# A change to a kernel

A Trainium2 kernel in Tile for eight cores. Each change is traced through the code before it is run; then its result is given, and at the end why.

## The inputs

From the reference program:

~~~python
kernel_name = 'mk_perceiver_d1_seqx_r4_191c13'
~~~

The reference program's inputs, by name, type and shape, before any split over the cores:

~~~text
x: bfloat16 [128, 32, 1024]
ctx_1024: bfloat16 [128, 257, 256]
mask_SxS2_ff0: bfloat16 [32, 257]
L0_attn_Lambda_ri: bfloat16 [64, 2]
L0_attn_p_ri: bfloat16 [64, 2]
L0_attn_q_ri: bfloat16 [64, 2]
L0_attn_Vc_ri: bfloat16 [64, 64, 2]
L0_attn_Ct_ri: bfloat16 [1, 64, 2]
L0_attn_Bp: bfloat16 [64, 1]
L0_attn_D: bfloat16 [1]
L0_attn_log_step: bfloat16 [1]
L0_ffn_A_w: bfloat16 [512, 1024]
L0_ffn_B_w: bfloat16 [1024, 512]
L0_ffn_Wq_w: bfloat16 [16, 1024]
L0_ffn_keys: bfloat16 [64, 16]
~~~

## The kernel

This version passes the check below. Parts that the changes do not touch are left out, as marked.

~~~python
import numpy as np
import ml_dtypes
import concourse.bass as bass
import concourse.tile as tile
from concourse import mybir
from concourse.kernels.custom_comms.operand import DstId, get_peer_info, remote_transfer
from concourse.libnrt import PhysicalAddress
A = mybir.AluOpType
F = mybir.ActivationFunctionType
AX = mybir.AxisListType
f32 = mybir.dt.float32
bf16 = mybir.dt.bfloat16
PSUM = bass.MemoryType.PSUM
NB = 16
NT = 4
EPS = 1e-5
def input_shard_spec():
    c = ("core_a", "core_b", "hbm")
    return {"x": (c, None, None), "ctx_1024": (c, None, None)}
def _consts():
    p = np.arange(128)
    ident = np.eye(128)
# ... lines 23 to 25 left out
    for bi in range(4):
# ... lines 27 to 50 left out
def kernel(tc, ins, outs):
    nc = tc.nc
    V, S, T, G = nc.vector, nc.scalar, nc.tensor, nc.gpsimd
# ... lines 54 to 57 left out
    cf_d = nc.inline_tensor(cf_np, name="const_f")
    from contextlib import ExitStack
    with ExitStack() as es:
        sb1 = es.enter_context(tc.tile_pool(name="sb1", bufs=1))
        sb2 = es.enter_context(tc.tile_pool(name="sb2", bufs=2))
        sb3 = es.enter_context(tc.tile_pool(name="sb3", bufs=3))
        psc = es.enter_context(tc.tile_pool(name="psc", bufs=2, space=PSUM))
        pmm = es.enter_context(tc.tile_pool(name="pmm", bufs=1, space=PSUM))
        pff = es.enter_context(tc.tile_pool(name="pff", bufs=1, space=PSUM))
        p1 = es.enter_context(tc.tile_pool(name="p1", bufs=1, space=PSUM))
        dr = es.enter_context(tc.tile_pool(name="dr", bufs=1, space=bass.MemoryType.DRAM))
        every = sb1.tile([128, 7, NT, 1024], bf16, name="every")
        xf = x[:, :, :].flatten_outer_dims()
        xt = [sb1.tile([128, 1024], bf16, name=f"x{t}") for t in range(NT)]
        cn = []
        def load_ctx(t, parts, extra=None):
            c = sb1.tile([128, 4, 2, 256], bf16, name=f"ctx{t}", tag="cx", bufs=3)
            cn.append(c)
            n = 4 // parts
            for i in range(parts):
                nc.sync.dma_start(
                    out=c[:, i * n:(i + 1) * n].rearrange("p b c f -> p b (c f)"),
                    in_=ctx[t * 4 + i * n:t * 4 + (i + 1) * n, 0:256, :].rearrange("b (p c) f -> p b (c f)", c=2))
                if extra is not None and i == 0:
                    nc.sync.dma_start(out=extra[:], in_=mask[:, :].unsqueeze(0).broadcast_to([4, 32, 257]))
        prm_b = sb1.tile([64, 6], bf16, name="prm_b")
        lam_b = sb1.tile([64, 2], bf16, name="lam_b")
        vc_b = sb1.tile([64, 64, 2], bf16, name="vc_b")
        bp_b = sb1.tile([64, 64], bf16, name="bp_b")
        ls_b = sb1.tile([64, 1], bf16, name="ls_b")
        d_b = sb1.tile([1, 1], bf16, name="d_b")
        cb = sb1.tile([128, 768], bf16, name="cb")
        cf = sb1.tile([128, 1672], f32, name="cf")
        warm = sb1.tile([1, 1], f32, name="warm")
        V.memset(warm[:], 0.0)
        v256 = sb1.tile([32, NT, 33], bf16, name="v256")
        V.memset(v256[:], 1.0)
        ctl = sb1.tile([NB, 256], bf16, name="ctl")
        nc.scalar.dma_start(out=xt[0][:, 512:1024], in_=xf[0:128, 512:1024])
        S.activation(warm[:], warm[:], F.Exp)
        nhalf = sb1.tile([128, 1], f32, name="nhalf")
        V.memset(nhalf[:], -0.5)
        mrep = sb1.tile([128, 257], bf16, name="mrep")
# ... lines 101 to 112 left out
        def load_v256(eng, t):
            eng.dma_start(
                out=v256[:, t, 0:32],
                in_=ctx[t * 4:t * 4 + 4, 256, :].rearrange("b (g d) -> b g d", d=32))
        load_v256(nc.gpsimd, 0)
        ident = cb[:, 0:128]
# ... lines 119 to 121 left out
        a_n = sb1.tile([128, 4, 1024], bf16, name="a_n")
        b_n = sb1.tile([128, 8, 512], bf16, name="b_n")
        wq = sb1.tile([16, 1024], bf16, name="wq")
        ky = sb1.tile([64, 16], bf16, name="ky")
# ... lines 126 to 138 left out
        v33 = [sb1.tile([128, 4, 2, 8, 33], bf16, name=f"v33_{t}") for t in range(2)]
        for t in range(2):
            V.memset(v33[t][:, :, :, :, 32:33], 1.0)
        ones = sb1.tile([128, 1], bf16, name="ones")
        V.memset(ones[:], 1.0)
        mz = sb1.tile([128, 32], bf16, name="mz")
        V.memset(mz[:], 0.0)
        mrows = [sb1.tile([128, 128], bf16, name=f"mrow{i}") for i in range(2)]
        for m in mrows:
            V.memset(m[:], 0.0)
        crow = sb1.tile([128, 1024], bf16, name="crow")
        V.memset(crow[:], 0.0)
        k256 = sb1.tile([128, 2, NB], bf16, name="k256")
        def tail_keys():
            V.tensor_copy(mz[0:32, :], mrep[0:32, 256:257].broadcast_to([32, 32]))
            ptl = p1.tile([128, 2, NB], bf16, name="ptl", tag="tr")
            for h in range(2):
                T.transpose(ptl[:, h], ctl[:, h * 128:(h + 1) * 128], ident[0:NB, 0:NB])
            V.tensor_copy(k256[:], ptl[:])
        kd = sb1.tile([128, NT, 4, 2, 32], bf16, name="kd")
        vd = sb1.tile([32, 2, 4, 8, 33], bf16, name="vd")
        def tails_k(t):
            for h in range(2):
                (V if t == 0 else G).tensor_tensor(
                    kd[:, t, :, h, :], indk[:, :, h, :],
                    k256[:, h, t * 4:t * 4 + 4].unsqueeze(2).broadcast_to([128, 4, 32]), A.mult)
        def tails_v(t):
            G.tensor_tensor(
                vd[:, t % 2].rearrange("p b g e -> p (b g) e"),
                ident[0:32, 0:32].unsqueeze(2).broadcast_to([32, 32, 33]),
                v256[:, t, :].unsqueeze(1).broadcast_to([32, 32, 33]), A.mult)
        def rstd_of(mv, name, scale=1.0):
            ve = sb3.tile([128, 2], f32, name=name, tag="rstd")
            if scale == 1.0:
                V.tensor_scalar(ve[:, 0:1], mv[:, 1:2], EPS, None, A.add)
            else:
                V.tensor_scalar(ve[:, 0:1], mv[:, 1:2], EPS, scale, A.add, A.mult)
            G.tensor_tensor(ve[:, 1:2], ve[:, 0:1], nhalf[:], A.pow)
            return ve[:, 1:2]
        def stats(src, name):
            st = sb3.tile([128, 2, 6], f32, name=name + "s", tag="bst")
            for i in range(2):
                V.bn_stats(st[:, i], src[:, i * 512:(i + 1) * 512])
            mv = sb3.tile([128, 2], f32, name=name + "m", tag="bmv")
            V.bn_aggr(mv[:], st[:])
            return mv
        rcs = sb1.tile([128, 16, 8], f32, name="rcs")
        xp, qT, et, kT, ex, an, x1T = {}, {}, {}, {}, {}, {}, {}
        qs = {}
        def q_stats(t):
            mv = stats(xt[t], f"q{t}")
            rs = rstd_of(mv, f"qr{t}", 32.0)
            xp[t] = sb2.tile([128, 2, 4, 4, 32], bf16, name="xp", bufs=3)
            for h in range(2):
                (V if t == 0 else G).tensor_copy(xp[t][:, h], xt[t][:, h * 512:(h + 1) * 512].rearrange("p (g r d) -> p r g d", g=4, r=4))
            qs[t] = (mv, rs)
        def q_norm(t):
            mv, rs = qs[t]
            qn = sb2.tile([128, 1024], bf16, name="qn", bufs=1)
            V.tensor_scalar(qn[:], xp[t][:].rearrange("p h r g d -> p (h r g d)"), mv[:, 0:1], rs, A.subtract, A.mult)
            qs[t] = qn
        def q_trans(t):
            pq = p1.tile([128, 2, 4, 128], bf16, name="pq", tag="tr")
            qv = qs[t][:].rearrange("p (h r k) -> p h r k", h=2, r=4)
            for h in range(2):
                for r in range(4):
                    T.transpose(pq[:, h, r], qv[:, h, r], ident)
            qT[t] = sb2.tile([128, 2, 4, 128], bf16, name="qT")
            V.tensor_copy(qT[t][:], pq[:])
        def q_tail(t, safe=False):
            pe = p1.tile([32, 128], f32, name="pe", tag="tr")
# ... lines 210 to 218 left out
            et[t] = sb2.tile([32, 128], bf16, name="et")
            S.activation(et[t][:], pe[:], F.Exp)
        def keys(i):
            t, bi = divmod(i, 4)
            pk = p1.tile([128, 2, 256], bf16, name="pk", tag="tr")
            for h in range(2):
                for c in range(2):
                    T.transpose(pk[:, h, c * 128:(c + 1) * 128], cn[t][:, bi, c, h * 128:(h + 1) * 128], ident)
            kT[i] = sb2.tile([128, 2, 256], bf16, name="kT", bufs=3)
            V.tensor_copy(kT[i][:], pk[:])
        def vals(i):
            t, bi = divmod(i, 4)
            G.tensor_copy(v33[t % 2][:, bi, :, :, 0:32], cn[t][:, bi].rearrange("p c (g d) -> p c g d", d=32))
        pss = {}
        def scores(i, safe=False):
            t, bi = divmod(i, 4)
            ps = [psc.tile([128, 2, 2, 2, 128], f32, name="ps") for _ in range(2)]
# ... lines 236 to 256 left out
        def expo(i, gp):
            e = sb3.tile([128, 2, 2, 2, 128], bf16, name="e", bufs=4)
            S.activation(e[:], pss[i][gp][:], F.Exp)
            ex[i, gp] = e
        nmT = {}
        place = select = None
        def max_setup():
            nonlocal place, select
            place = sb1.tile([8, 56], bf16, name="place")
            V.memset(place[:], 0.0)
            V.tensor_copy(place[:, 24:32], ident[0:8, 0:8])
            select = sb1.tile([128, 8, 128], bf16, name="select", tag="s4a")
            V.tensor_copy(select[:], ident[:, 0:8].unsqueeze(2).broadcast_to([128, 8, 128]))
        def maxes(i):
            t, bi = divmod(i, 4)
            qb = sb1.tile([128, 2, 4, 32], bf16, name="qb", tag="s4b")
            V.tensor_copy(qb[:], qT[t][:, :, :, bi * 32:bi * 32 + 32])
            m8 = sb1.tile([128, 8], f32, name="m8", tag="s4c")
            for h in range(2):
                for g in range(4):
                    lo = 32 * g
                    pm = p1.tile([128, 257], f32, name="pmax", tag="pv")
# ... lines 279 to 289 left out
            mb = sb1.tile([128, 8], bf16, name="m8b", tag="s4d")
            V.tensor_scalar(mb[:], m8[:], -1.0, None, A.mult)
            pt = p1.tile([8, 128], bf16, name="pmt", tag="tr")
            T.transpose(pt[:], mb[:], ident)
            nmT[i] = sb1.tile([128, 128], bf16, name=f"nmT{bi}", tag=f"nmT{bi}")
# ... lines 295 to 297 left out
        def values(i, gp):
            t, bi = divmod(i, 4)
            if gp == 0:
                pv = pvs[i] = p1.tile([128, 8, 33], f32, name="pv", tag="pv")
# ... lines 302 to 314 left out
            an[i] = sb1.tile([128, 8, 32], bf16, name=f"an{bi}", tag=f"an{bi}", bufs=2)
            V.tensor_tensor(an[i][:], pv[:, :, 0:32], rc.unsqueeze(2).broadcast_to([128, 8, 32]), A.mult)
        toep = sb1.tile([128, 1024], bf16, name="toep")
        def s4_gen():
# ... lines 319 to 323 left out
            eye2 = sb1.tile([64, 128], f32, name="eye2")
            G.tensor_copy(eye2[:].rearrange("p (c j) -> p c j", c=2),
                          ident[0:64, 0:64].unsqueeze(1).broadcast_to([64, 2, 64]))
            w = sb1.tile([64, 128], f32, name="s4w")
            G.tensor_tensor(w[:].rearrange("p (c j) -> p c j", c=2),
                            vc_b[:].rearrange("p j c -> p c j"),
                            bp_b[:].unsqueeze(1).broadcast_to([64, 2, 64]), A.mult)
            X = sb1.tile([64, 2, 2], f32, name="s4X")
            Y = sb1.tile([64, 2, 2], f32, name="s4Y")
# ... lines 333 to 335 left out
            prm = sb1.tile([64, 20], f32, name="prm")
            t1 = sb1.tile([64, 2, 2, 2], f32, name="s4t1")
            t2 = sb1.tile([64, 2, 2, 2], f32, name="s4t2")
# ... lines 339 to 349 left out
            ex = sb1.tile([64, 1], f32, name="s4ex")
# ... lines 351 to 353 left out
            kpad = dr.tile([1, 1536], bf16, name="kpad")
            nc.sync.dma_start(out=kpad[:, 0:512], in_=crow[1:2, 0:512])
            pp = pmm.tile([128, 19], f32, name="pp", tag="mm")
            T.matmul(pp[:], lhsT=eye2[:], rhs=prm[:, 0:19], start=True, stop=True)
            pm = sb1.tile([128, 19], f32, name="pm")
            V.tensor_copy(pm[:], pp[:])
            a = sb1.tile([128, 512], f32, name="s4a")
            b = sb1.tile([128, 512], f32, name="s4b")
            c = sb1.tile([128, 512], f32, name="s4c")
            d = sb1.tile([128, 512], f32, name="s4d")
# ... lines 364 to 371 left out
            ts = sb1.tile([128, 8, 8], f32, name="s4ts")
            pt = [pmm.tile([128, 4, 8], f32, name="pt0", tag="mm"), pff.tile([128, 4, 8], f32, name="pt1", tag="ff")]
            def recip(q):
                cols = slice(q * 128, (q + 1) * 128)
                V.reciprocal(c[:, cols], d[:, cols])
                G.tensor_tensor(a[:, cols], a[:, cols], c[:, cols], A.mult)
                G.tensor_tensor(b[:, cols], b[:, cols], c[:, cols], A.mult)
            def fold(q):
                for ab, part in ((a, slice(0, 8)), (b, slice(8, 16))):
                    for h in range(2):
                        lo = 64 * h
                        T.matmul(pt[h][:, q, :], lhsT=ab[lo:lo + 64, q * 128:(q + 1) * 128], rhs=pm[lo:lo + 64, part],
                                 start=(q == 0 and ab is a), stop=(q == 3 and ab is b), skip_group_check=True)
# ... lines 385 to 399 left out
            z = sb1.tile([128, 12, 8], f32, name="s4z")
            ar = sb1.tile([128, 2, 8], f32, name="s4ar")
            def tx(i):
                return ts[:, :, 2 * i:2 * i + 2].rearrange("p o c -> p c o")
            def both(v):
                return v.unsqueeze(1).broadcast_to([128, 2, 8])
            def m(o, p, q, op=A.mult):
                G.tensor_tensor(o, p, q, op)
# ... lines 408 to 423 left out
            pb = sb1.tile([128, 16, 16], f32, name="s4pb")
# ... lines 425 to 427 left out
            bs = sb1.tile([128, 16], f32, name="s4bs")
            V.tensor_reduce(bs[:], pb[:], AX.X, A.add)
            pkk = pmm.tile([128, 8], f32, name="pkk", tag="mm")
            T.matmul(pkk[:], lhsT=dc, rhs=bs[:, 0:8], start=True, stop=False)
            T.matmul(pkk[:], lhsT=ds, rhs=bs[:, 8:16], start=False, stop=True)
            ks = sb1.tile([128, 8], f32, name="ks")
            V.tensor_copy(ks[:], pkk[:])
            V.tensor_tensor(ks[0:1, 0:1], ks[0:1, 0:1], d_b[:], A.add)
            kb = sb1.tile([128, 8], bf16, name="kb")
# ... lines 437 to 439 left out
            hank = sb1.tile([128, 1024], bf16, name="hank", tag="s4d")
# ... lines 441 to 443 left out
            cs = sb1.tile([128, 4, 8], f32, name="cs")
# ... lines 445 to 449 left out
            pc = pmm.tile([128, 1], f32, name="pc", tag="mm")
            T.matmul(pc[:], lhsT=tri, rhs=cs[:, 3, 7:8], start=True, stop=True)
            cr = sb1.tile([128, 1], f32, name="cr")
            V.tensor_copy(cr[:], pc[:])
            crb = sb1.tile([128, 8], bf16, name="crb")
            V.tensor_scalar(crb[:], cs[:, 3], cr[:], None, A.add)
            nc.sync.dma_start(out=crow[0:1, :].rearrange("a (p e) -> a p e", e=8), in_=crb[:])
            for h in range(2):
                ph = (p1 if h else pmm).tile([128, 512], f32, name="ph", tag="tr" if h else "mm")
                T.matmul(ph[:], lhsT=flip, rhs=hank[:, h * 512:(h + 1) * 512], start=True, stop=True)
                (S.copy if h else V.tensor_copy)(toep[:, h * 512:(h + 1) * 512], ph[:])
        def conv(po, lhs, h, last=True, part=None):
            n = 0 if part != 1 else 1
            for hh in range(h + 1) if part is None else (part,):
                for r in range(4):
                    off = 512 * (h - hh) - 32 * r
                    if off >= 0:
                        o, w = po[:, :], toep[:, off:off + 512]
                    else:
                        o, w = po[:, -off:512], toep[:, 0:512 + off]
                    T.matmul(o, lhsT=lhs(hh, r), rhs=w, start=(n == 0), stop=(last and hh == h and r == 3),
                             skip_group_check=True)
                    n += 1
        aT = sb1.tile([128, 8, 512], bf16, name="aT")
        bT = sb1.tile([128, 4, 1024], bf16, name="bT")
        wT = sb1.tile([128, 8, 64], bf16, name="wT")
        def weights_gen():
            ac = a_n
            am = sb1.tile([128, 8], f32, name="am")
            def centre(j):
                S.activation(aT[:, 2 * j:2 * j + 2, :].rearrange("p a b -> p (a b)"), a_n[:, j], F.Copy, scale=-1.0 / 1024, accum_out=am[:, j:j + 1])
            def b_part(j):
                pw = pff.tile([128, 8, 128], bf16, name="pw2", tag="ff")
                for i in range(8):
                    T.transpose(pw[:, i], b_n[:, i, j * 128:(j + 1) * 128], ident)
                V.tensor_scalar(bT[:, j, :], pw[:].rearrange("p j n -> p (j n)"), 2.0, None, A.mult)
            def shift(j):
                V.tensor_scalar(ac[:, j], a_n[:, j], am[:, j:j + 1], None, A.add)
            def a_part(m2, copy):
                pw = pff.tile([128, 2, 4, 128], bf16, name="pw", tag="ff")
                for i in range(2):
                    for j in range(4):
                        T.transpose(pw[:, i, j], ac[:, j, (m2 * 2 + i) * 128:(m2 * 2 + i + 1) * 128], ident)
                copy(aT[:, m2 * 2:m2 * 2 + 2, :], pw[:].rearrange("p i j n -> p i (j n)"))
# ... lines 494 to 522 left out
            pk = pff.tile([16, 64], bf16, name="pkey", tag="ff")
            T.transpose(pk[:], ky[:], ident[0:64, 0:64])
            kyT = sb1.tile([16, 64], bf16, name="kyT")
# ... lines 526 to 529 left out
            pw = pff.tile([128, 8, 64], f32, name="pwt", tag="ff")
# ... lines 531 to 540 left out
        x2s, st2s = {}, {}
        def rest1(t):
            x1 = sb2.tile([128, 2, 4, 128], bf16, name="x1T")
            xv = xp[t][:].rearrange("p h r g d -> p h r (g d)")
            for h in range(2):
                px = pmm.tile([128, 4, 128], f32, name="px", tag="mm")
# ... lines 547 to 556 left out
            x1s = sb2.tile([128, 1024], bf16, name="x1s", bufs=2)
            st = sb3.tile([128, 2, 6], f32, name="c_st", tag="bst")
            for h in range(2):
                pi = pmm.tile([128, 512], f32, name="pi", tag="mm")
# ... lines 561 to 568 left out
            mv = sb3.tile([128, 2], f32, name="c_mv", tag="bmv")
            V.bn_aggr(mv[:], st[:])
            mb = sb2.tile([128, 1], bf16, name="mb")
# ... lines 572 to 574 left out
            x2 = x2s[t] = sb2.tile([128, 1024], bf16, name="x2", bufs=2)
            st2 = sb3.tile([128, 2, 6], f32, name="f_st", tag="bst2", bufs=2)
            for h in range(2):
                p = pmm.tile([128, 512], f32, name="po", tag="mm")
# ... lines 579 to 586 left out
                V.scalar_tensor_tensor(x2[:, h * 512:(h + 1) * 512], p[:], rs, x1s[:, h * 512:(h + 1) * 512],
                                       A.mult, A.add)
                V.bn_stats(st2[:, h], x2[:, h * 512:(h + 1) * 512])
                if h == 0:
                    yield
            st2s[t] = st2
        def rest1_last(t):
            x1 = sb2.tile([128, 2, 4, 128], bf16, name="x1T")
            xv = xp[t][:].rearrange("p h r g d -> p h r (g d)")
            px = psc.tile([128, 2, 4, 128], f32, name="pxl", tag="ps")
            for h in range(2):
                for r in range(4):
                    T.matmul(px[:, h, r, :], lhsT=xv[:, h, r], rhs=ident, start=(r == 0), stop=False,
                             skip_group_check=True)
                for bi in range(4):
                    T.matmul(px[:, h, :, bi * 32:bi * 32 + 32],
                             lhsT=an[4 * t + bi][:, h * 4:h * 4 + 4, :],
                             rhs=ident.rearrange("p (r s) -> p r s", r=4), start=False, stop=(bi == 3),
                             skip_group_check=True)
                (V.tensor_copy if h else S.copy)(x1[:, h], px[:, h])
            yield
            x1s = sb2.tile([128, 1024], bf16, name="x1s", bufs=2)
            st = sb3.tile([128, 2, 6], f32, name="c_st", tag="bst")
            pi = psc.tile([128, 2, 512], f32, name="pil", tag="ps")
            for h in range(2):
                pv_ = pi[:, h].rearrange("p (g r d) -> p r g d", g=4, r=4)
                for r in range(4):
                    T.matmul(pv_[:, r], lhsT=x1[:, h, r, :], rhs=ident.rearrange("p (g d) -> p g d", g=4),
                             start=(r == 0), stop=(r == 3), skip_group_check=True)
                S.copy(x1s[:, h * 512:(h + 1) * 512], pi[:, h])
                V.bn_stats(st[:, h], x1s[:, h * 512:(h + 1) * 512])
            mv = sb3.tile([128, 2], f32, name="c_mv", tag="bmv")
            V.bn_aggr(mv[:], st[:])
            mb = sb2.tile([128, 1], bf16, name="mb")
            V.tensor_scalar(mb[:], mv[:, 0:1], -1.0, None, A.mult)
            rs = rstd_of(mv, f"cr{t}")
            yield
            po = psc.tile([128, 2, 512], f32, name="pol", tag="ps")
            conv(po[:, 0], lambda hh, r: x1[:, hh, r, :], 0, last=False, part=0)
            yield
            conv(po[:, 1], lambda hh, r: x1[:, hh, r, :], 1, last=False, part=0)
            yield
            conv(po[:, 1], lambda hh, r: x1[:, hh, r, :], 1, last=False, part=1)
            mean_row(t, mb)
            yield
            x2 = x2s[t] = sb2.tile([128, 1024], bf16, name="x2", bufs=2)
            st2 = sb3.tile([128, 2, 6], f32, name="f_st", tag="bst2", bufs=2)
            for h in range(2):
                T.matmul(po[:, h], lhsT=mrows[t % 2][:], rhs=crow[:, h * 512:(h + 1) * 512], start=False, stop=True,
                         skip_group_check=True)
            for h in range(2):
                V.scalar_tensor_tensor(x2[:, h * 512:(h + 1) * 512], po[:, h], rs, x1s[:, h * 512:(h + 1) * 512],
                                       A.mult, A.add)
            st2s[t] = st2
        def rest2_last(t, send, store):
            x2 = x2s[t]
            u2T = sb2.tile([128, 8, 128], bf16, name="u2T", bufs=1)
            pu = psc.tile([128, 2, 8, 128], bf16, name="pul", tag="ps")
            psr = pmm.tile([128, 64], f32, name="psrl", tag="mm")
            pz = pff.tile([128, 512], f32, name="pz", tag="ff")
            for h in range(2):
                for m in range(4 * h, 4 * h + 4):
                    T.transpose(pu[:, h, m % 4], x2[:, m * 128:(m + 1) * 128], ident)
                (V.tensor_copy if h else S.copy)(u2T[:, 4 * h:4 * h + 4], pu[:, h, 0:4])
            for h in range(2):
                V.bn_stats(st2s[t][:, h], x2[:, h * 512:(h + 1) * 512])
            for h in range(2):
                for m in range(4 * h, 4 * h + 4):
                    T.matmul(psr[:], lhsT=u2T[:, m], rhs=wT[:, m], start=(m == 0), stop=(m == 7))
            mv2 = sb3.tile([128, 2], f32, name="f_mv", tag="bmv2", bufs=2)
            V.bn_aggr(mv2[:], st2s[t][:])
            rs2 = rstd_of(mv2, f"fr{t}")
            s0 = sb2.tile([128, 64], f32, name="s0")
            S.copy(s0[:], psr[:])
            r8, gt, scale = gate(s0, rs2)
            for m in range(8):
                T.matmul(pz[:], lhsT=u2T[:, m], rhs=aT[:, m], start=(m == 0), stop=(m == 7))
            pf = psc.tile([128, 2, 512], f32, name="pfl", tag="ps")
            T.matmul(pf[:, 1], lhsT=ident, rhs=x2[:, 512:1024], start=True, stop=False, skip_group_check=True)
            zg = sb2.tile([128, 64, 8], bf16, name="zg")
            zf = zg[:].rearrange("p e k -> p (e k)")
            zT = sb2.tile([128, 4, 128], bf16, name="zT")
            pzv = pz[:].rearrange("p (e k) -> p e k", k=8)
            for q in range(2):
                e = slice(32 * q, 32 * q + 32)
                V.scalar_tensor_tensor(zg[:, e], pzv[:, e], scale,
                                       gt[:, e].unsqueeze(2).broadcast_to([128, 32, 8]), A.mult, A.mult)
            for q in range(2):
                pzt = p1.tile([128, 2, 128], bf16, name="pztl", tag="pv" if q else "tr")
                for n in range(2):
                    T.transpose(pzt[:, n], zf[:, (2 * q + n) * 128:(2 * q + n + 1) * 128], ident)
                (V.tensor_copy if q else S.copy)(zT[:, 2 * q:2 * q + 2], pzt[:])
            o = sb2.tile([128, 1024], bf16, name="o")
            for n in range(2):
                for h in range(2):
                    T.matmul(pf[:, h], lhsT=zT[:, n], rhs=bT[:, n, h * 512:(h + 1) * 512], start=(n == 0 and h == 0),
                             stop=False, skip_group_check=True)
            for h in range(2):
                for n in range(2, 4):
                    T.matmul(pf[:, h], lhsT=zT[:, n], rhs=bT[:, n, h * 512:(h + 1) * 512], start=False,
                             stop=(n == 3), skip_group_check=True)
            V.tensor_tensor(o[:, 0:512], pf[:, 0], x2[:, 0:512], A.add)
            send(t, o, 0, NT - 1)
            S.copy(o[:, 512:1024], pf[:, 1])
            send(t, o, 1, NT)
            store()
        def mean_row(t, mb):
            pm_ = p1.tile([1, 128], f32, name="pmean", tag="tr")
            T.matmul(pm_[:], lhsT=mb[:], rhs=ident, start=True, stop=True)
            V.tensor_copy(mrows[t % 2][0:1, :], pm_[:])
        def gate(s0, rs2):
            r8 = sb2.tile([128, 16], f32, name="r8")
            s1 = sb2.tile([128, 64], f32, name="s1")
            s2 = sb2.tile([128, 64], f32, name="s2")
            nm = sb2.tile([128, 4], f32, name="nm")
            V.max(r8[:, 0:8], s0[:])
            V.scalar_tensor_tensor(nm[:, 0:1], r8[:, 0:1], -1.0, rs2, A.mult, A.mult)
            eg = sb2.tile([128, 64], f32, name="eg")
            S.activation(eg[:], s0[:], F.Exp, bias=nm[:, 0:1], scale=rs2)
            V.match_replace(s1[:], r8[:, 0:8], s0[:], -3e38)
            V.max(r8[:, 8:16], s1[:])
            V.match_replace(s2[:], r8[:, 8:16], s1[:], -3e38)
            gt = sb2.tile([128, 64], f32, name="gt")
            V.scalar_tensor_tensor(gt[:], s2[:], -3e38, eg[:], A.is_le, A.mult, accum_out=nm[:, 1:2])
            V.reciprocal(nm[:, 2:3], nm[:, 1:2])
            V.tensor_tensor(nm[:, 3:4], nm[:, 2:3], rs2, A.mult)
            return r8, gt, nm[:, 3:4]
        def rest2(t, send):
            x2 = x2s[t]
            u2T = sb2.tile([128, 8, 128], bf16, name="u2T", bufs=1)
            pu = pff.tile([128, 8, 128], bf16, name="pu", tag="ff")
            for m in range(8):
                T.transpose(pu[:, m], x2[:, m * 128:(m + 1) * 128], ident)
            S.copy(u2T[:, 0:4], pu[:, 0:4])
            V.tensor_copy(u2T[:, 4:8], pu[:, 4:8])
            mv2 = sb3.tile([128, 2], f32, name="f_mv", tag="bmv2", bufs=2)
            V.bn_aggr(mv2[:], st2s[t][:])
            rs2 = rstd_of(mv2, f"fr{t}")
            yield
            psr = pff.tile([128, 64], f32, name="psr", tag="ff")
            for m in range(8):
                T.matmul(psr[:], lhsT=u2T[:, m], rhs=wT[:, m], start=(m == 0), stop=(m == 7))
            s0 = sb2.tile([128, 64], f32, name="s0")
            V.tensor_copy(s0[:], psr[:])
            yield
            r8, gt, scale = gate(s0, rs2)
            pz = pff.tile([128, 512], f32, name="pz", tag="ff")
            for m in range(4):
                T.matmul(pz[:], lhsT=u2T[:, m], rhs=aT[:, m], start=(m == 0), stop=False)
            yield
            for m in range(4, 8):
                T.matmul(pz[:], lhsT=u2T[:, m], rhs=aT[:, m], start=False, stop=(m == 7))
            zg = sb2.tile([128, 64, 8], bf16, name="zg")
            V.scalar_tensor_tensor(zg[:], pz[:].rearrange("p (e k) -> p e k", k=8), scale,
                                   gt[:].unsqueeze(2).broadcast_to([128, 64, 8]), A.mult, A.mult)
            yield
            zf = zg[:].rearrange("p e k -> p (e k)")
            pzt = pff.tile([128, 4, 128], bf16, name="pzt", tag="ff")
            for n in range(4):
                T.transpose(pzt[:, n], zf[:, n * 128:(n + 1) * 128], ident)
            zT = sb2.tile([128, 4, 128], bf16, name="zT")
            V.tensor_copy(zT[:], pzt[:])
            yield
            o = sb2.tile([128, 1024], bf16, name="o")
            for h in range(2):
                pf = pff.tile([128, 512], f32, name="pf", tag="ff")
                for n in range(4):
                    T.matmul(pf[:], lhsT=zT[:, n], rhs=bT[:, n, h * 512:(h + 1) * 512], start=(n == 0), stop=(n == 3))
                V.tensor_tensor(o[:, h * 512:(h + 1) * 512], pf[:], x2[:, h * 512:(h + 1) * 512], A.add)
                yield
            send(t, o, slice(0, 2), t)
        of = out[:, :, :].flatten_outer_dims().rearrange("(r t p) (h f) -> t p r h f", r=8, p=128, h=2)
        late = []
        total = []
        flags = sb1.tile([128, 8, 1], f32, name="flags")
        redo = nc.dram_tensor("redo", [8, 128, NT * 1024], bf16, kind="Internal")
# ... lines 763 to 766 left out
        with tc.collective(replica_groups=[list(range(8))], shared_outs=[every[:], flags[:], redo[:]], sems=NT + 3) as cc, \
                tc.manual_schedule():
            def send(t, o, h, k):
                cols = slice(0, 1024) if isinstance(h, slice) else slice(h * 512, (h + 1) * 512)
                pat = of[t].rearrange("p r h f -> p r (h f)")[:, :, cols]
                if k == 0:
                    cc.wait_entry_barrier(synchronizes=[every[:]])
                for arm in tc.SwitchCoreId([mybir.EngineType.Pool], n=128):
                    rank = arm.logical % 8
                    base = arm.logical - rank
                    if rank:
                        peer = get_peer_info(arm.pa, phys[base])
                        cc.remote_dma_fused([remote_transfer(
                            dst_ids=[DstId(rid=phys[base].rid, pnc=phys[base].pnc)],
                            dma_engine_mask=peer.peer_dma_mask, remote_sem=cc.sems[k].sem,
                            src=o[:, cols], dst=every[:, rank - 1, t, cols])])
                late.append((k, pat, o[:, cols], every[:, :, t, cols]))
            def store():
                while late:
                    k, pat, own, got = late.pop(0)
                    for arm in tc.SwitchCoreId([mybir.EngineType.Pool, mybir.EngineType.SP], n=128):
                        if arm.logical % 8 == 0:
                            inc = sum(get_peer_info(phys[arm.logical + q], arm.pa).peer_dma_mask.bit_count()
                                      for q in range(1, 8))
                            cc.wait_inc(cc.sems[k], inc, acquire=[got])
                            nc.sync.dma_start(out=pat[:, 0], in_=own)
                            nc.sync.dma_start(out=pat[:, 1:8], in_=got)
            def nxt(it):
                return next(it, None)
            s4 = s4_gen()
# ... lines 797 to 805 left out
            def s4_step(i, p):
                if (i, p) in s4_at:
                    nxt(s4)
            for i in range(17):
# ... lines 810 to 857 left out
                if bi == (1 if t else 0) and t + 1 < NT:
                    q_stats(t + 1)
                if bi == 2 and 0 < t < NT - 1:
                    q_trans(t + 1)
                if bi == 3 and t + 1 < NT:
                    tails_k(t + 1)
                    tails_v(t + 1)
                if bi == 2:
                    store()
            ra = rest1_last(3)
            nxt(ra)
            nxt(r1)
            nxt(ra)
            nxt(r2)
            r2 = rest2(2, send)
            nxt(r2)
            nxt(ra)
            nxt(ra)
            nxt(r2)
            nxt(ra)
            c1 = sb1.tile([128, 128], f32, name="c1", tag="s4a")
            c2 = sb1.tile([128, 128], f32, name="c2", tag="s4b")
            bad = sb1.tile([128, 2], f32, name="bad")
            rf = rcs[:].rearrange("p i g -> p (i g)")
            V.tensor_scalar(c1[:], rf, 1e-15, None, A.is_ge)
            V.scalar_tensor_tensor(c2[:], rf, 1e15, c1[:], A.is_le, A.mult, accum_out=bad[:, 0:1])
            V.tensor_scalar(bad[:, 0:1], bad[:, 0:1], -1.0, 128.0, A.mult, A.add)
            on = sb1.tile([128, 128], f32, name="on", tag="s4c")
            G.memset(on[:], 1.0)
            nxt(r2)
            nxt(ra)
            nxt(r2)
            nxt(r2)
            pb = p1.tile([128, 1], f32, name="pbad", tag="tr")
            T.matmul(pb[:], lhsT=on[:], rhs=bad[:, 0:1], start=True, stop=True)
            V.tensor_copy(bad[:, 1:2], pb[:])
            nxt(r2)
            nxt(r2)
            nxt(r2)
            store()
            inc = cc.remote_dma_broadcast_einops(flags[:], bad[:, 1:2], remote_sem=cc.sems[NT + 1],
                                                 repeat="R p f -> S p R f")
            cc.wait_inc(cc.sems[NT + 1], inc, acquire=[flags[:]])
            rest2_last(3, send, store)
            fm = sb1.tile([128, 1], f32, name="fm")
            V.tensor_reduce(fm[:], flags[:].rearrange("p r f -> p (r f)"), AX.X, A.max)
            fi = sb1.tile([128, 1], mybir.dt.int32, name="fi")
            V.tensor_copy(fi[:], fm[:])
            anybad = nc.values_load(fi[0:1, 0:1], min_val=0, max_val=16384)
            with tc.If(anybad > 0):
                max_setup()
                del cn[:]
                for t in range(NT):
                    load_ctx(t, 1)
                    q_stats(t)
# ... lines 913 to 930 left out
                    def resend(t, o, h, k):
                        return cc.remote_dma_broadcast_einops(
                            redo[:, :, t * 1024:(t + 1) * 1024], o[:], remote_sem=cc.sems[NT + 2],
                            repeat="R p f -> S R p f")
# ... lines 935 to 937 left out
                    total.append(resend(*o_t[0]))
                cc.wait_inc(cc.sems[NT + 2], sum(total), acquire=[redo[:, :, :]])
                for t in range(NT):
                    nc.sync.dma_start(out=of[t].rearrange("p r h f -> p r (h f)"),
                                      in_=redo[:, :, t * 1024:(t + 1) * 1024].rearrange("r p f -> p r f"))
~~~

## The check

Each version is built for the chip and then run in the instruction-level simulator with its race detector on. The run must end, and the outputs must be finite and agree with the reference within bounds. A version can fail by a data race, a semaphore race, a deadlock, NaN or inf, wrong values, a read of memory that it has not written, or a refusal by the build. The simulator fills memory that was never written with NaN and refuses most reads of bytes that still belong to an earlier tile. Tile gives a tile its slot at its first write; tiles of one tag take their slots in the order in which the code first writes them, while other ready work may be reordered; a deadlock over slots is found when the kernel is built.

## Change 1, to the kernel above

~~~diff
--- before.py
+++ after.py
@@ -61,11 +61,13 @@
         sb1 = es.enter_context(tc.tile_pool(name="sb1", bufs=1))
         sb2 = es.enter_context(tc.tile_pool(name="sb2", bufs=2))
         sb3 = es.enter_context(tc.tile_pool(name="sb3", bufs=3))
-        psc = es.enter_context(tc.tile_pool(name="psc", bufs=2, space=PSUM))
         pmm = es.enter_context(tc.tile_pool(name="pmm", bufs=1, space=PSUM))
         pff = es.enter_context(tc.tile_pool(name="pff", bufs=1, space=PSUM))
         p1 = es.enter_context(tc.tile_pool(name="p1", bufs=1, space=PSUM))
         dr = es.enter_context(tc.tile_pool(name="dr", bufs=1, space=bass.MemoryType.DRAM))
+        banks = es.enter_context(ExitStack())
+        psc = banks.enter_context(tc.tile_pool(name="psc", bufs=2, space=PSUM))
+        pq4 = None
         every = sb1.tile([128, 7, NT, 1024], bf16, name="every")
         xf = x[:, :, :].flatten_outer_dims()
         xt = [sb1.tile([128, 1024], bf16, name=f"x{t}") for t in range(NT)]
@@ -321,7 +323,7 @@
             ec = cf[:, 1032:1288].rearrange("p (o i) -> p o i", o=16)
             dc, ds = cf[:, 1288:1416], cf[:, 1416:1544]
             tri = cf[:, 1544:1672]
-            eye2 = sb1.tile([64, 128], f32, name="eye2")
+            eye2 = sb1.tile([64, 128], f32, name="eye2", tag="s4d")
             G.tensor_copy(eye2[:].rearrange("p (c j) -> p c j", c=2),
                           ident[0:64, 0:64].unsqueeze(1).broadcast_to([64, 2, 64]))
             w = sb1.tile([64, 128], f32, name="s4w")
@@ -593,27 +595,28 @@
         def rest1_last(t):
             x1 = sb2.tile([128, 2, 4, 128], bf16, name="x1T")
             xv = xp[t][:].rearrange("p h r g d -> p h r (g d)")
-            px = psc.tile([128, 2, 4, 128], f32, name="pxl", tag="ps")
-            for h in range(2):
+            for h in range(2):
+                px = pq4.tile([128, 4, 128], f32, name="pxl", tag="qb" if h else "qa")
                 for r in range(4):
-                    T.matmul(px[:, h, r, :], lhsT=xv[:, h, r], rhs=ident, start=(r == 0), stop=False,
+                    T.matmul(px[:, r, :], lhsT=xv[:, h, r], rhs=ident, start=(r == 0), stop=False,
                              skip_group_check=True)
                 for bi in range(4):
-                    T.matmul(px[:, h, :, bi * 32:bi * 32 + 32],
+                    T.matmul(px[:, :, bi * 32:bi * 32 + 32],
                              lhsT=an[4 * t + bi][:, h * 4:h * 4 + 4, :],
                              rhs=ident.rearrange("p (r s) -> p r s", r=4), start=False, stop=(bi == 3),
                              skip_group_check=True)
-                (V.tensor_copy if h else S.copy)(x1[:, h], px[:, h])
+                (V.tensor_copy if h else S.copy)(x1[:, h], px[:])
             yield
             x1s = sb2.tile([128, 1024], bf16, name="x1s", bufs=2)
             st = sb3.tile([128, 2, 6], f32, name="c_st", tag="bst")
-            pi = psc.tile([128, 2, 512], f32, name="pil", tag="ps")
-            for h in range(2):
-                pv_ = pi[:, h].rearrange("p (g r d) -> p r g d", g=4, r=4)
+            for h in range(2):
+                pi = pq4.tile([128, 512], f32, name="pil", tag="qd" if h else "qc")
+                pv_ = pi[:].rearrange("p (g r d) -> p r g d", g=4, r=4)
                 for r in range(4):
                     T.matmul(pv_[:, r], lhsT=x1[:, h, r, :], rhs=ident.rearrange("p (g d) -> p g d", g=4),
                              start=(r == 0), stop=(r == 3), skip_group_check=True)
-                S.copy(x1s[:, h * 512:(h + 1) * 512], pi[:, h])
+                S.copy(x1s[:, h * 512:(h + 1) * 512], pi[:])
+            for h in range(2):
                 V.bn_stats(st[:, h], x1s[:, h * 512:(h + 1) * 512])
             mv = sb3.tile([128, 2], f32, name="c_mv", tag="bmv")
             V.bn_aggr(mv[:], st[:])
@@ -621,48 +624,51 @@
             V.tensor_scalar(mb[:], mv[:, 0:1], -1.0, None, A.mult)
             rs = rstd_of(mv, f"cr{t}")
             yield
-            po = psc.tile([128, 2, 512], f32, name="pol", tag="ps")
-            conv(po[:, 0], lambda hh, r: x1[:, hh, r, :], 0, last=False, part=0)
-            yield
-            conv(po[:, 1], lambda hh, r: x1[:, hh, r, :], 1, last=False, part=0)
-            yield
-            conv(po[:, 1], lambda hh, r: x1[:, hh, r, :], 1, last=False, part=1)
-            mean_row(t, mb)
+            po = [pq4.tile([128, 512], f32, name="pol", tag=q) for q in ("qa", "qb")]
+            conv(po[0][:], lambda hh, r: x1[:, hh, r, :], 0, last=False, part=0)
+            yield
+            conv(po[1][:], lambda hh, r: x1[:, hh, r, :], 1, last=False, part=0)
+            yield
+            mean_row(t, mb, S.copy)
+            conv(po[1][:], lambda hh, r: x1[:, hh, r, :], 1, last=False, part=1)
             yield
             x2 = x2s[t] = sb2.tile([128, 1024], bf16, name="x2", bufs=2)
-            st2 = sb3.tile([128, 2, 6], f32, name="f_st", tag="bst2", bufs=2)
-            for h in range(2):
-                T.matmul(po[:, h], lhsT=mrows[t % 2][:], rhs=crow[:, h * 512:(h + 1) * 512], start=False, stop=True,
+            for h in range(2):
+                T.matmul(po[h][:], lhsT=mrows[t % 2][:], rhs=crow[:, h * 512:(h + 1) * 512], start=False, stop=True,
                          skip_group_check=True)
             for h in range(2):
-                V.scalar_tensor_tensor(x2[:, h * 512:(h + 1) * 512], po[:, h], rs, x1s[:, h * 512:(h + 1) * 512],
+                V.scalar_tensor_tensor(x2[:, h * 512:(h + 1) * 512], po[h][:], rs, x1s[:, h * 512:(h + 1) * 512],
                                        A.mult, A.add)
-            st2s[t] = st2
-        def rest2_last(t, send, store):
+        def rest2_end(t, send, bank):
             x2 = x2s[t]
-            u2T = sb2.tile([128, 8, 128], bf16, name="u2T", bufs=1)
-            pu = psc.tile([128, 2, 8, 128], bf16, name="pul", tag="ps")
-            psr = pmm.tile([128, 64], f32, name="psrl", tag="mm")
-            pz = pff.tile([128, 512], f32, name="pz", tag="ff")
-            for h in range(2):
-                for m in range(4 * h, 4 * h + 4):
-                    T.transpose(pu[:, h, m % 4], x2[:, m * 128:(m + 1) * 128], ident)
-                (V.tensor_copy if h else S.copy)(u2T[:, 4 * h:4 * h + 4], pu[:, h, 0:4])
-            for h in range(2):
-                V.bn_stats(st2s[t][:, h], x2[:, h * 512:(h + 1) * 512])
-            for h in range(2):
-                for m in range(4 * h, 4 * h + 4):
-                    T.matmul(psr[:], lhsT=u2T[:, m], rhs=wT[:, m], start=(m == 0), stop=(m == 7))
-            mv2 = sb3.tile([128, 2], f32, name="f_mv", tag="bmv2", bufs=2)
-            V.bn_aggr(mv2[:], st2s[t][:])
-            rs2 = rstd_of(mv2, f"fr{t}")
+            half = [slice(0, 512), slice(512, 1024)]
+            u2T = sb2.tile([128, 8, 128], bf16, name="u2T", bufs=2)
+            for h in range(2):
+                pu = bank["pu"][h]([128, 4, 128], bf16, name="pul")
+                for m in range(4):
+                    T.transpose(pu[:, m], x2[:, (4 * h + m) * 128:(4 * h + m + 1) * 128], ident)
+                S.copy(u2T[:, 4 * h:4 * h + 4], pu[:])
+            yield
+            psr = bank["psr"]([128, 64], f32, name="psrl")
+            for m in range(8):
+                T.matmul(psr[:], lhsT=u2T[:, m], rhs=wT[:, m], start=(m == 0), stop=(m == 7))
             s0 = sb2.tile([128, 64], f32, name="s0")
             S.copy(s0[:], psr[:])
+            st2 = st2s.get(t)
+            if st2 is None:
+                st2 = sb3.tile([128, 2, 6], f32, name="f_st", tag="bst2", bufs=2)
+                for h in range(2):
+                    V.bn_stats(st2[:, h], x2[:, half[h]])
+            mv2 = sb3.tile([128, 2], f32, name="f_mv", tag="bmv2", bufs=2)
+            V.bn_aggr(mv2[:], st2[:])
+            rs2 = rstd_of(mv2, f"fr{t}")
+            yield
             r8, gt, scale = gate(s0, rs2)
+            yield
+            pz = bank["pz"]([128, 512], f32, name="pzl")
             for m in range(8):
                 T.matmul(pz[:], lhsT=u2T[:, m], rhs=aT[:, m], start=(m == 0), stop=(m == 7))
-            pf = psc.tile([128, 2, 512], f32, name="pfl", tag="ps")
-            T.matmul(pf[:, 1], lhsT=ident, rhs=x2[:, 512:1024], start=True, stop=False, skip_group_check=True)
+            yield
             zg = sb2.tile([128, 64, 8], bf16, name="zg")
             zf = zg[:].rearrange("p e k -> p (e k)")
             zT = sb2.tile([128, 4, 128], bf16, name="zT")
@@ -671,29 +677,36 @@
                 e = slice(32 * q, 32 * q + 32)
                 V.scalar_tensor_tensor(zg[:, e], pzv[:, e], scale,
                                        gt[:, e].unsqueeze(2).broadcast_to([128, 32, 8]), A.mult, A.mult)
+            yield
+            pf = [bank["pf"][h]([128, 512], f32, name="pfl") for h in range(2)]
+            own = [h for h in range(2) if h or t < NT - 1]
+            for h in own:
+                T.matmul(pf[h][:], lhsT=ident, rhs=x2[:, half[h]], start=True, stop=False, skip_group_check=True)
             for q in range(2):
-                pzt = p1.tile([128, 2, 128], bf16, name="pztl", tag="pv" if q else "tr")
+                pzt = bank["pzt"][q]([128, 2, 128], bf16, name="pztl")
                 for n in range(2):
                     T.transpose(pzt[:, n], zf[:, (2 * q + n) * 128:(2 * q + n + 1) * 128], ident)
                 (V.tensor_copy if q else S.copy)(zT[:, 2 * q:2 * q + 2], pzt[:])
+            yield
             o = sb2.tile([128, 1024], bf16, name="o")
-            for n in range(2):
+            for q in range(2):
                 for h in range(2):
-                    T.matmul(pf[:, h], lhsT=zT[:, n], rhs=bT[:, n, h * 512:(h + 1) * 512], start=(n == 0 and h == 0),
-                             stop=False, skip_group_check=True)
-            for h in range(2):
-                for n in range(2, 4):
-                    T.matmul(pf[:, h], lhsT=zT[:, n], rhs=bT[:, n, h * 512:(h + 1) * 512], start=False,
-                             stop=(n == 3), skip_group_check=True)
-            V.tensor_tensor(o[:, 0:512], pf[:, 0], x2[:, 0:512], A.add)
-            send(t, o, 0, NT - 1)
-            S.copy(o[:, 512:1024], pf[:, 1])
-            send(t, o, 1, NT)
-            store()
-        def mean_row(t, mb):
+                    for n in range(2 * q, 2 * q + 2):
+                        T.matmul(pf[h][:], lhsT=zT[:, n], rhs=bT[:, n, half[h]], start=(n == 0 and h not in own),
+                                 stop=(n == 3), skip_group_check=True)
+            for h in range(2):
+                if h in own:
+                    S.copy(o[:, half[h]], pf[h][:])
+                else:
+                    V.tensor_tensor(o[:, half[h]], pf[h][:], x2[:, half[h]], A.add)
+                if t == NT - 1:
+                    send(t, o, h, NT - 1 + h)
+            if t < NT - 1:
+                send(t, o, slice(0, 2), t)
+        def mean_row(t, mb, copy=V.tensor_copy):
             pm_ = p1.tile([1, 128], f32, name="pmean", tag="tr")
             T.matmul(pm_[:], lhsT=mb[:], rhs=ident, start=True, stop=True)
-            V.tensor_copy(mrows[t % 2][0:1, :], pm_[:])
+            copy(mrows[t % 2][0:1, :], pm_[:])
         def gate(s0, rs2):
             r8 = sb2.tile([128, 16], f32, name="r8")
             s1 = sb2.tile([128, 64], f32, name="s1")
@@ -713,7 +726,7 @@
             return r8, gt, nm[:, 3:4]
         def rest2(t, send):
             x2 = x2s[t]
-            u2T = sb2.tile([128, 8, 128], bf16, name="u2T", bufs=1)
+            u2T = sb2.tile([128, 8, 128], bf16, name="u2T", bufs=2)
             pu = pff.tile([128, 8, 128], bf16, name="pu", tag="ff")
             for m in range(8):
                 T.transpose(pu[:, m], x2[:, m * 128:(m + 1) * 128], ident)
@@ -864,17 +877,32 @@
                     tails_v(t + 1)
                 if bi == 2:
                     store()
+            banks.close()
+            pq4 = banks.enter_context(tc.tile_pool(name="pq4", bufs=1, space=PSUM))
+            def bank(pool, tag):
+                return lambda shape, dtype, name: pool.tile(shape, dtype, name=name, tag=tag)
+            mm, ff, tr, pvb = bank(pmm, "mm"), bank(pff, "ff"), bank(p1, "tr"), bank(p1, "pv")
+            qa, qb, qc, qd = (bank(pq4, q) for q in ("qa", "qb", "qc", "qd"))
             ra = rest1_last(3)
             nxt(ra)
             nxt(r1)
             nxt(ra)
             nxt(r2)
-            r2 = rest2(2, send)
-            nxt(r2)
-            nxt(ra)
+            store()
+            r2 = rest2_end(2, send, dict(pu=(ff, mm), psr=tr, pz=ff, pzt=(tr, tr), pf=(pvb, mm)))
+            rl = rest2_end(3, send, dict(pu=(qc, qd), psr=tr, pz=qa, pzt=(qc, qd), pf=(qb, ff)))
             nxt(ra)
             nxt(r2)
             nxt(ra)
+            nxt(r2)
+            nxt(ra)
+            nxt(r2)
+            nxt(ra)
+            nxt(r2)
+            nxt(rl)
+            nxt(r2)
+            nxt(r2)
+            nxt(rl)
             c1 = sb1.tile([128, 128], f32, name="c1", tag="s4a")
             c2 = sb1.tile([128, 128], f32, name="c2", tag="s4b")
             bad = sb1.tile([128, 2], f32, name="bad")
@@ -885,25 +913,26 @@
             on = sb1.tile([128, 128], f32, name="on", tag="s4c")
             G.memset(on[:], 1.0)
             nxt(r2)
-            nxt(ra)
-            nxt(r2)
-            nxt(r2)
+            store()
+            nxt(rl)
+            nxt(rl)
             pb = p1.tile([128, 1], f32, name="pbad", tag="tr")
             T.matmul(pb[:], lhsT=on[:], rhs=bad[:, 0:1], start=True, stop=True)
             V.tensor_copy(bad[:, 1:2], pb[:])
-            nxt(r2)
-            nxt(r2)
-            nxt(r2)
-            store()
+            nxt(rl)
+            nxt(rl)
+            nxt(rl)
             inc = cc.remote_dma_broadcast_einops(flags[:], bad[:, 1:2], remote_sem=cc.sems[NT + 1],
                                                  repeat="R p f -> S p R f")
             cc.wait_inc(cc.sems[NT + 1], inc, acquire=[flags[:]])
-            rest2_last(3, send, store)
+            store()
             fm = sb1.tile([128, 1], f32, name="fm")
             V.tensor_reduce(fm[:], flags[:].rearrange("p r f -> p (r f)"), AX.X, A.max)
             fi = sb1.tile([128, 1], mybir.dt.int32, name="fi")
             V.tensor_copy(fi[:], fm[:])
             anybad = nc.values_load(fi[0:1, 0:1], min_val=0, max_val=16384)
+            banks.close()
+            psc = banks.enter_context(tc.tile_pool(name="psc2", bufs=2, space=PSUM))
             with tc.If(anybad > 0):
                 max_setup()
                 del cn[:]
~~~

### Trace

**Step 1. The hunks, in order.**
- Pools: `psc` moves into an inner `banks` ExitStack, entered after `dr`; `pq4 = None`.
- `eye2` takes tag `s4d` in `sb1`.
- `rest1_last`: `px`, `pi` and `po` become one-bank tiles under `qa`..`qd`. The mean row is copied by `S.copy` before conv part 1. `st2` is gone.
- `rest2_last` becomes the generator `rest2_end(t, send, bank)`, with banks by dictionary, for t=2 and t=3.
- `mean_row` gains a `copy` argument; `u2T` goes to bufs=2 in both places.
- Tail: `banks.close()`, `pq4` opened, a new interleave of `ra`, `r2`, `rl`, more `store()` calls, the flags exchange after tile 3; then `pq4` closed and `psc2` opened before the `If`.

**Step 2. PSUM budget.** A `ps` tile is 2·2·2·128 f32 = 4096 bytes, two banks, and bufs=2 gives four. `mm`, `ff`, `tr` and `pv` take one each, so eight. After the close, `qa`..`qd` hold at most 512 f32 = 2048 bytes each, four banks: eight again. `psc2` takes four after the second close. `psc` is the last pool entered, so closing it early respects nesting. `scores` and `rest1_last` read `psc` and `pq4` from the enclosing scope at call time, and both names are rebound in that scope. Could a `ps` tile still be live at the close? `rest1_last(3)` consumes `an[12..15]`, which come after the exponentials, and the printed reader of `pss` is `expo`. Tile orders reuse by its dependencies.

**Step 3. Generator positions.** `rest1_last` has parts ra1 (px), ra2 (pi, rs), ra3 (po[0]), ra4 (po[1] part 0), ra5 (mean row, part 1), ra6 (x2). `rest2_end` has parts 1 (u2T), 2 (psr, stats), 3 (gate), 4 (pz), 5 (zg), 6 (pf, zT), 7 (o, send). The calls read: ra1, r1, ra2, old r2, store, ra3, r2-1, ra4, r2-2, ra5, r2-3, ra6, r2-4, rl-1, r2-5, r2-6, rl-2, r2-7, store, rl-3, rl-4, `pb`, rl-5, rl-6, rl-7. That is seven each for r2 and rl, and six for ra, so every generator reaches its end. `x2s[3]` is set in ra6, before rl-1. `x2s[2]` and `st2s[2]` come from `rest1(2)`, advanced by `nxt(r1)` before r2-1; `rest1`'s middle is left out, but the old `rest2(2)` read `st2s[2]` in its first part after the same calls.

**Step 4. Does any bank tag wait on a later reader?**
- `qa`: px0, copied in ra1; po[0], read in ra6; pz(3), written in rl-4.
- `qb`: px1, po[1] (read in ra6), then pf0(3) in rl-6.
- `qc`/`qd`: pi, copied in ra2; pu(3) in rl-1, copied there; pzt(3) in rl-6.
- `ff`: pu0(2), copied in r2-1; pz(2) in r2-4, read in r2-5; pf1(3) in rl-6.
- `mm`: pu1(2) in r2-1, then pf1(2) from r2-6 to r2-7.
- `tr`: psr(2) copied in r2-2, `pmean` in ra5, two `pztl` in turn each copied in r2-6, psr(3) copied in rl-2, then `pbad`.
- `pv`: pf0(2) from r2-6 to r2-7, after the last `an`.

Every reader of an old tile precedes the new tile's first write in code, so no slot cycle forms.

**Step 5. Accumulation bits.** The Trainium skill's PSUM page says `first_mm` clears the bits of the whole bank over the written quadrants. For px, `start=(r == 0)` clears once per bank, r=1..3 overwrite clear columns, and the `an` matmuls add. For po[1], part 0 starts with n=0; part 1 sets n=1 and never starts; the `crow` matmul has `start=False`. A mean-row matmul between them lands in `tr`, another bank. For pf, t=2 has own=[0,1]: identity matmuls start both banks and zT matmuls use `start=False`, four per half, stop at n=3. For t=3, own=[1]: half 0 starts at n=0 and has x2 added by `V.tensor_tensor`; half 1 gets x2 from identity. Each half receives x2 exactly once. The transposes between go to `tr`, or to `qc`/`qd`, and touch no pf bank.

**Step 6. SBUF rotation.** `u2T(2)` is read through r2-4 and `u2T(3)` is written in rl-1. `x2(3)` replaces `x2(1)`, whose last reader is the old r2. `rstd` has three slots: cr3 (ra2 to ra6), fr2 (r2-2 to r2-3), fr3 (rl-2 to rl-3), no conflict. `nm`, `gt`, `s0` and `zg` have two slots for tiles 2 and 3. `f_st` for t=3 is made in rl-2 because `st2s.get(3)` is None, and both halves are written before `bn_aggr`.

**Step 7. `o` and `store`.** `o(3)` takes the slot of `o(1)`. Its local DMA is issued by the first new `store()` and its send by the old r2, both before rl-7. The second `store()` empties k=2. The last covers k=3 and k=4, sent by `send(t, o, h, NT - 1 + h)`. Semaphores 0..4 serve the tiles, 5 the flags, 6 redo: seven, as `sems=NT + 3`.

**Step 8. Could cores wait in a ring?** Only `arm.logical % 8 == 0` waits in `store()`. Its wait on sems[1] or sems[2] needs the peers' sends, which come in their code before the flags wait. Every core broadcasts flags after rl-7 without needing anything from the collector at that point. `bad[:, 1:2]` is written from `pb` before the broadcast. The chain is acyclic, and each k keeps its own semaphore and one waiter.

**Step 9. `eye2` in `s4d`.** First writes in code are eye2, d, hank, then m8b in the `If`. Its printed reader is `T.matmul(pp[:], lhsT=eye2[:], ...)`, ahead of `d`'s creation. That closes the printed part; `s4_gen` lines 333 to 353 and 364 to 371 are left out.

**Step 10. Space and legality.** `u2T` adds 2048 bytes per partition and the retag gives back 512, so growth is 1536. The total is not formed here. PSUM reads are on Scalar and Vector with one PSUM input each; GpSimd gets none. Transposes write bf16 tiles from bf16 data. `mean_row` by `S.copy` writes SBUF.

**Step 11. Recompute.** `psc2` gives `scores` the name `psc` again before the `If`. Printed lines there name neither `rest1_last` nor the removed `rest2_last`; lines 913 to 930 are left out.

**Step 12. Weighing.** No printed line yields a fault. The riskiest new access is `pf` of tile 2 in `pv`/`mm`, held across r2-6 and r2-7 while other generators run; only rl-2 intervenes, and it uses `tr`. The remaining doubt is SBUF room. The version is expected to pass.

Verdict before the run: it passes the check (chance of passing: 83 in 100).

### Result

The version passed the check.

## Why change 1 passed

A near version deadlocked:

~~~text
concourse.bass_interp.DeadlockException: Deadlock detected!
Tile o_2525 (needed by I-2534, InstTensorTensor from kernel.py::701) is waiting for a slot of tag 'o' (without tag= or offset=, a tile's tag is its name) of pool 'sb2' (bufs=2); all of that tag's slots are held by o_2021, o_2359.
If the tiles on a line above must be live at the same time, raise bufs= for their tag or give some of them another tag.
Core 0, ins I-2535, BassTileSwitchBlock from kernel.py::787 deadlocked waiting for instruction I-2534, InstTensorTensor from kernel.py::701 to complete in instruction I-2535
[cut]
~~~

From that version to this one:

~~~diff
--- before.py
+++ after.py
@@ -889,4 +889,5 @@
             nxt(ra)
             nxt(r2)
+            store()
             r2 = rest2_end(2, send, dict(pu=(ff, mm), psr=tr, pz=ff, pzt=(tr, tr), pf=(pvb, mm)))
             rl = rest2_end(3, send, dict(pu=(qc, qd), psr=tr, pz=qa, pzt=(qc, qd), pf=(qb, ff)))
@@ -913,4 +914,5 @@
             G.memset(on[:], 1.0)
             nxt(r2)
+            store()
             nxt(rl)
             nxt(rl)
~~~

The tight place is tag `o` of `sb2`, which has two slots. `late.append((k, pat, o[:, cols], every[:, :, t, cols]))` keeps each `o` needed until `store()` issues `nc.sync.dma_start(out=pat[:, 0], in_=own)`. Tile 3's `o`, first written in `rl`'s last part, therefore needs the local DMA of tile 1's `o` to stand earlier in the code.

Here it does: the first added `store()` follows the old `r2`'s last step, and the second follows `r2`'s seventh, both before that part. In the kernel before the change, the `store()` ahead of the flags broadcast, with `rest2_last` after it, did this.

The near version lacks both added calls, so its next drain follows tile 3's write. Its message says o_2525, needed by I-2534 (an InstTensorTensor), waits while o_2021 and o_2359 hold both slots. Counted from the diff's hunk headers, line 701 is the add that only tile 3 reaches, so those are tiles 3, 1 and 2, and I-2534 is `V.tensor_tensor(o[:, half[h]], pf[h][:], x2[:, half[h]], A.add)`. The switch block I-2535, that tile's `send` (line 787 is its `tc.SwitchCoreId`), waits behind it. The slot count and holders come from the message; the readers come from the code. One added call alone, at either place, was not run.

On a chip. No chip run of this version is shown, and a pass in the simulator leaves that open.

The trace in hindsight. The forecast was right. Step 7 decided it: "Its local DMA is issued by the first new `store()`", before `rl`'s last part. Recounted: seven parts each for `r2` and `rl`, six for `ra`; eight PSUM banks; seven semaphores; growth 2048 − 512 = 1536 bytes. The wait in step 8 is narrower than it reads: `cc.wait_inc`, as called here, only declares that the count will come and itself holds no engine, so in `store()` it is the DMA that reads `got` that waits for the peers. Step 12 ranked `pf` of tile 2 as riskiest; the near run shows that the `o` slots were the place that broke.

The result settles the open SBUF room of step 10 as far as the build goes. Step 9 rested on left-out `s4_gen` lines for `eye2`, step 2 partly on the left-out body of `scores`, and step 11 on left-out lines of the recompute; the pass covers the first two.

To carry over. When a change reorders a pipeline's tail under `tc.manual_schedule()`, check that each deferred read of a pooled tile, such as an entry in a list that a later call drains, is issued in code before the write that needs that tile's slot again, counting slots against tiles still listed.
